# A change to a kernel

A Trainium2 kernel in raw Bass. Each change is traced through the code before it is run; then its result is given, and at the end why.

## The inputs

From the reference program:

~~~python
kernel_name = 'mk_decoder_preln_d4_seqx_r8_38d19d'
~~~

The reference program's inputs, by name, type and shape:

~~~text
x: float32 [32, 64, 256]
ctx_2048: float32 [32, 64, 256]
mask_Bx1xSxS_fk0: float32 [32, 1, 64, 64]
L0_attn_Wq: float32 [256, 256]
L0_attn_bq: float32 [256]
L0_attn_Wk: float32 [256, 256]
L0_attn_bk: float32 [256]
L0_attn_Wv: float32 [256, 256]
L0_attn_bv: float32 [256]
L0_attn_Wo: float32 [256, 256]
L0_attn_bo: float32 [256]
L0_xattn_w: float32 [256]
L0_xattn_u: float32 [256]
L0_ffn_w_gate: float32 [1024, 256]
L0_ffn_w_up: float32 [1024, 256]
L0_ffn_w_down: float32 [256, 1024]
L1_attn_wq: float32 [256, 256]
L1_attn_wk: float32 [256, 64]
L1_attn_wv: float32 [256, 64]
L1_attn_wo: float32 [256, 256]
L1_xattn_Wq: float32 [256, 256]
L1_xattn_Wg: float32 [256, 256]
L1_xattn_bg: float32 [256]
L1_xattn_Wkv: float32 [512, 256]
L1_xattn_Wo: float32 [256, 256]
L1_ffn_w1: float32 [704, 256]
L1_ffn_w2: float32 [704, 256]
L1_ffn_w3: float32 [256, 704]
L2_attn_Win: float32 [1024, 256]
L2_attn_Wconv: float32 [512, 1, 4]
L2_attn_bconv: float32 [512]
L2_attn_Wx: float32 [160, 512]
L2_attn_Wdt: float32 [512, 128]
L2_attn_bdt: float32 [512]
L2_attn_Wout: float32 [256, 512]
L2_attn_A_log: float32 [512, 16]
L2_attn_D: float32 [512]
L2_xattn_Wq: float32 [256, 256]
L2_xattn_Wk: float32 [256, 256]
L2_xattn_Wv: float32 [256, 256]
L2_xattn_Wo: float32 [256, 256]
L2_xattn_gate: float32 [1, 32, 1, 1]
L2_ffn_gate_W_packed: int32 [2048, 128]
L2_ffn_gate_scales: float32 [2048, 8]
L2_ffn_up_W_packed: int32 [2048, 128]
L2_ffn_up_scales: float32 [2048, 8]
L2_ffn_down_W_packed: int32 [256, 1024]
L2_ffn_down_scales: float32 [256, 64]
L3_attn_Wqkv: float32 [8192, 256]
L3_attn_Wz: float32 [4096, 256]
L3_attn_Wb: float32 [32, 256]
L3_attn_Wa: float32 [32, 256]
L3_attn_conv_w: float32 [8192, 4]
L3_attn_dt_bias: float32 [32]
L3_attn_A_log: float32 [32]
L3_attn_norm_w: float32 [128]
L3_attn_Wout: float32 [256, 4096]
L3_xattn_decay: float32 []
L3_xattn_W_in: float32 [256, 256]
L3_xattn_b_in: float32 [256]
L3_xattn_W_out: float32 [256, 256]
L3_xattn_b_out: float32 [256]
L3_xattn_gamma: float32 [256]
L3_xattn_beta: float32 [256]
L3_ffn_gate_w: float32 [256, 32]
L3_ffn_wg: float32 [32, 256, 96]
L3_ffn_wu: float32 [32, 256, 96]
L3_ffn_wd: float32 [32, 96, 256]
L3_ffn_sg: float32 [256, 192]
L3_ffn_su: float32 [256, 192]
L3_ffn_sd: float32 [192, 256]
~~~

## The kernel

This version passes the check below. Parts that the changes do not touch are left out, as marked.

~~~python
from contextlib import ExitStack
import numpy as np
import concourse.bass as bass
from concourse import mybir
F32 = mybir.dt.float32
BF16 = mybir.dt.bfloat16
I32 = mybir.dt.int32
ALU = mybir.AluOpType
ACT = mybir.ActivationFunctionType
AX = mybir.AxisListType
P = 128
B, S, D = 32, 64, 256
TOK = B * S
NT = TOK // P
BPT = P // S
DC = D // P
CH = 512
NCH = TOK // CH
TPC = CH // P
# ... lines 20 to 22 left out
def flat(ap):
    return ap.rearrange("p a b -> p (a b)")
def tile_of(t, i):
    return flat(t[:, bass.ds(i, 1), :])
def bc(ap, n):
    return ap.unsqueeze(2).broadcast_to([ap.shape[0], ap.shape[1], n])
def bcm(ap, n):
    return ap.unsqueeze(1).broadcast_to([ap.shape[0], n, ap.shape[1]])
# ... lines 31 to 33 left out
    def sb(self, name, shape, dt=F32):
        return self.ctx.enter_context(self.nc.sbuf_tensor(f"{self.tag}_{name}", shape, dt))
    def ps(self, name, shape, dt=F32):
        return self.ctx.enter_context(self.nc.psum_tensor(f"{self.tag}_{name}", shape, dt))
    def sem(self, *names):
        s = [self.ctx.enter_context(self.nc.semaphore(f"{self.tag}_{n}")) for n in names]
        self.ctx.callback(self.zero, s)
        return s[0] if len(s) == 1 else s
# ... lines 42 to 44 left out
            def _(sp):
                for sem in sems:
                    sp.sem_clear(sem)
# ... lines 48 to 59 left out
            def _(sp):
                sp.dma_start(g.ident[:, :], ident).then_inc(x_loaded, 16)
                sp.dma_start(g.X[:, :, :], xv).then_inc(x_loaded, 16)
                sp.sem_inc(cx_free, 1)
                with nc.sync.Fori(0, NCH) as i:
                    sp.wait_ge(cx_free, 1)
                    sp.sem_inc(cx_free, -1)
                    sp.dma_start(cx[:, :, :], cv[:, bass.ds(i * TPC, TPC), :]).then_inc(cx_loaded, 16)
            @block.tensor
            def _(pe):
                pe.wait_ge(x_loaded, 32)
                pe.sem_inc(t_free, 1)
                with nc.tensor.Fori(0, NCH) as i:
                    pe.wait_ge(cx_loaded, 16)
                    pe.sem_inc(cx_loaded, -16)
                    pe.wait_ge(t_free, 1)
                    pe.sem_inc(t_free, -1)
                    for c in range(DC):
                        for j in range(TPC):
                            mm = pe.transpose(pt[c][:, j * P:(j + 1) * P], cx[:, j, c * P:(c + 1) * P], g.ident[:, :])
                    mm.then_inc(t_ready, 1)
            @block.scalar
            def _(act):
                with nc.scalar.Fori(0, NCH) as i:
                    act.wait_ge(t_ready, 1)
                    act.sem_inc(t_ready, -1)
                    act.sem_inc(cx_free, 1)
                    act.activation(g.CT[:, 0, bass.ds(i * CH, CH)], pt[0][:, :], ACT.Copy)
                    act.activation(g.CT[:, 1, bass.ds(i * CH, CH)], pt[1][:, :], ACT.Copy).then_inc(t_free, 1)
            @block.gpsimd
            def _(pool):
                pool.memset(g.ones[:, :], 1.0)
                pool.memset(g.eps[:, :], LN_EPS)
# ... lines 93 to 123 left out
            def _(act):
                act.preload_act_table_set("natural_log_exp_and_others")
                for i in range(NCH):
                    tiles = slice(i * TPC, (i + 1) * TPC)
                    act.wait_ge(stats_ready, 1)
                    act.sem_inc(stats_ready, -1)
                    act.activation(rs[:, tiles], mv[:, tiles, 1], ACT.Ln, bias=g.eps[:, 0:1])
                    act.drain()
                    act.activation(rs[:, tiles], rs[:, tiles], ACT.Exp, scale=-0.5).then_inc(rstd_ready, 1)
                for i in range(NCH):
                    act.wait_ge(t0_ready, 1)
                    act.sem_inc(t0_ready, -1)
                    act.activation(g.XT[:, 0, i * CH:(i + 1) * CH], pt[:, i, 0, :], ACT.Copy)
            @block.tensor
            def _(pe):
                for i in range(NCH):
                    pe.wait_ge(xn_ready, 1)
                    pe.sem_inc(xn_ready, -1)
                    for c in range(DC):
                        for j in range(TPC):
                            src = g.XN[:, i * TPC + j, c * P:(c + 1) * P] if step == 1 else g.XN[:, i * TPC + j, c::2]
                            mm = pe.transpose(pt[:, i, c, j * P:(j + 1) * P], src, g.ident[:, :])
                        mm.then_inc(t0_ready if c == 0 else t1_ready, 1)
def attention(nc, g, tag, w, hd, scale, rope=False, bias=False, mask_dram=None, gate=None):
    H = D // hd
    R = 32 // hd
    PP = R // 2
    SW = DC * R * S
# ... lines 152 to 156 left out
    with ExitStack() as ctx:
# ... lines 158 to 161 left out
        wo = s.sb("wo", [P, DC, D])
# ... lines 163 to 171 left out
        xs = s.sb("xs", [P, DC, P])
# ... lines 173 to 183 left out
        ob = s.sb("ob", [P, DC, P])
        oT = s.sb("oT", [P, DC, P])
        psc = s.ps("psc", [P, 4, CH])
        ptr = s.ps("ptr", [P, 2, CH])
# ... lines 188 to 200 left out
        nl = 16 * (len(consts) + (mask_dram is not None))
        heads = lambda t: t.rearrange("p r (h k) -> p r h k", k=S)
        rows = lambda t: t.rearrange("p (c s) -> p c s", s=S)
        def take(eng, sem, n=1):
# ... lines 205 to 218 left out
        with nc.Block() as block:
            @block.sync
            def _(sp):
                for dst, name in consts:
                    sp.dma_start(dst[tuple(slice(None) for _ in dst.shape)], w[name]).then_inc(w_loaded, 16)
                if mask_dram is not None:
                    sp.dma_start(mall[:, :, :], mask_dram.rearrange("(t b) o q k -> (b o q) t k", b=BPT)).then_inc(w_loaded, 16)
# ... lines 226 to 263 left out
                def project(i, wt, chunks, src, done):
                    take(pe, pm_free)
                    for n, c in enumerate(chunks):
                        for kc in range(DC):
                            mm = pe.matmul(pm[:, n * P:(n + 1) * P], wt[:, kc, c * P:(c + 1) * P],
                                           src[:, kc, bass.ds(i * P, P)], start=kc == 0, stop=kc == DC - 1)
                    mm.then_inc(done, 1)
# ... lines 271 to 480 left out
            def _(dve):
# ... lines 482 to 535 left out
                def divide(p):
                    take(dve, rs_ready)
                    ps = po[:, 0, :].rearrange("p (c t) -> p c t", c=DC)
# ... lines 539 to 597 left out
def l0_xattn(nc, g, a):
    layer_norm(nc, g, "0x")
    with ExitStack() as ctx:
# ... lines 601 to 606 left out
        loaded, pre_ready, exp_ready, yT_ready, t_ready, t_free = s.sem(
            "loaded", "pre_ready", "exp_ready", "yT_ready", "t_ready", "t_free")
        by_batch = lambda t: t[:, 0:TOK].rearrange("p (b t) -> p b t", t=S)
        with nc.Block() as block:
            @block.sync
            def _(sp):
                sp.dma_start(wu[:, :, :], a["wkv_wu"]).then_inc(loaded, 16)
            @block.vector
            def _(dve):
# ... lines 616 to 618 left out
                for c in range(DC):
# ... lines 620 to 656 left out
                    for n in range(NCH):
                        dve.wait_ge(t_ready, 1)
                        dve.sem_inc(t_ready, -1)
                        xs = g.X[:, n * TPC:(n + 1) * TPC, c * P:(c + 1) * P]
                        dve.tensor_tensor(xs, xs, pt[:, n, :].rearrange("p (j d) -> p j d", d=P), ALU.add)
            @block.scalar
            def _(act):
                for c in range(DC):
                    act.wait_ge(pre_ready, 1)
                    act.sem_inc(pre_ready, -1)
                    act.activation(a2[:, :], a2[:, :], ACT.Exp)
                    act.activation(e2[:, :], e2[:, :], ACT.Exp).then_inc(exp_ready, 1)
                    act.wait_ge(pre_ready, 1)
                    act.sem_inc(pre_ready, -1)
                    act.activation(e1[:, :], e1[:, :], ACT.Exp)
                    act.activation(no[:, :], no[:, :], ACT.Exp).then_inc(exp_ready, 1)
            @block.tensor
            def _(pe):
                for c in range(DC):
                    pe.wait_ge(yT_ready, 1)
                    pe.sem_inc(yT_ready, -1)
                    for n in range(NCH):
                        for j in range(TPC):
                            t0 = (n * TPC + j) * P
                            mm = pe.transpose(pt[:, n, j * P:(j + 1) * P], yT[:, t0:t0 + P], g.ident[:, :])
                        mm.then_inc(t_ready, 1)
def bit_ffn(nc, g, tag, wg_d, wu_d, wd_d, hidden, add_eps):
    HP = -(-hidden // (2 * P)) * 2 * P
    HC, HW = HP // P, HP // 2
    with ExitStack() as ctx:
        s = Scope(nc, ctx, tag)
        wf = [s.sb(f"wf{k}", [P, DC * HP]) for k in range(3)]
        wq = [s.sb(f"wq{k}", [P, DC * HP], BF16) for k in range(3)]
# ... lines 690 to 712 left out
        py = s.ps("py", [P, D])
        (w_loaded, asum_ready, total_ready, wq_ready, xq_ready, px_ready, xqT_ready, gate_ready, up_ready, sc_ready,
         e_ready, hq_ready, ph_ready, hqT_ready, y_ready) = s.sem(
# ... lines 716 to 727 left out
        with nc.Block() as block:
            @block.sync
            def _(sp):
                for t, d in zip(wf, (wg_d, wu_d, wd_d)):
                    sp.dma_start(t[:, :], d.rearrange("p a b -> p (a b)")).then_inc(w_loaded, 16)
            @block.vector
            def _(dve):
                dve.tensor_copy(identb[:, :], g.ident[:, :])
                dve.wait_ge(w_loaded, 48)
                for k in range(3):
                    last = dve.tensor_reduce(asum[:, k:k + 1], wf[k][:, :], AX.X, ALU.add, apply_absolute_value=True)
                last.then_inc(asum_ready, 1)
# ... lines 740 to 748 left out
                for k in range(3):
                    last = dve.tensor_scalar(wq[k][:, :], wf[k][:, :], -1.0, None, ALU.max)
                last.then_inc(wq_ready, 1)
                with nc.vector.Fori(0, NT) as i:
# ... lines 753 to 775 left out
                    dve.wait_ge(y_ready, 1)
                    dve.sem_inc(y_ready, -1)
                    xr = tile_of(g.X, i)
                    dve.scalar_tensor_tensor(xr, py[:, :], gs[:, 3:4], xr, ALU.mult, ALU.add)
            @block.scalar
            def _(act):
                act.preload_act_table_set("silu_and_others")
                with nc.scalar.Fori(0, NT) as i:
                    act.wait_ge(px_ready, 1)
                    act.sem_inc(px_ready, -1)
                    act.activation(xqT[:, :], px[:, :], ACT.Copy).then_inc(xqT_ready, 1)
# ... lines 787 to 790 left out
                    act.activation(e[:, :].rearrange("p (a b) -> p a b", a=2), pg[:, :, 0:HW], ACT.Silu,
                                   scale=gs[:, 0:1]).then_inc(e_ready, 1)
                    act.wait_ge(ph_ready, 1)
                    act.sem_inc(ph_ready, -1)
                    act.activation(hqT[:, :], ph[:, :], ACT.Copy).then_inc(hqT_ready, 1)
            @block.tensor
            def _(pe):
                pe.wait_ge(asum_ready, 1)
                pe.sem_inc(asum_ready, -1)
                pe.matmul(pw[:, 0:3], g.ones[:, :], asum[:, 0:3], start=True, stop=True).then_inc(total_ready, 1)
                pe.wait_ge(wq_ready, 1)
                pe.sem_inc(wq_ready, -1)
                with nc.tensor.Fori(0, NT) as i:
# ... lines 804 to 810 left out
                    for dst, w, done in ((pg, wq[0], gate_ready), (pu, wq[1], up_ready)):
                        for n in range(2):
                            for kc in range(DC):
                                mm = pe.matmul(dst[:, n, 0:HW], xqT[:, kc * P:(kc + 1) * P],
                                               w[:, kc * HP + n * HW:kc * HP + (n + 1) * HW], start=kc == 0, stop=kc == DC - 1)
                        mm.then_inc(done, 1)
                    pe.wait_ge(hq_ready, 1)
                    pe.sem_inc(hq_ready, -1)
                    for c in range(HC):
                        mm = pe.transpose(ph[:, c * P:(c + 1) * P], hq[:, c * P:(c + 1) * P], identb[:, :])
                    mm.then_inc(ph_ready, 1)
                    pe.wait_ge(hqT_ready, 1)
                    pe.sem_inc(hqT_ready, -1)
                    for c in range(HC):
                        mm = pe.matmul(py[:, :], hqT[:, c * P:(c + 1) * P], wq[2][:, c * D:(c + 1) * D], start=c == 0,
                                       stop=c == HC - 1)
                    mm.then_inc(y_ready, 1)
def l0_ffn(nc, g, a):
    layer_norm(nc, g, "0f")
    bit_ffn(nc, g, "f0", a["l0f_wg"], a["l0f_wu"], a["l0f_wd"], 1024, True)
def l1_ffn(nc, g, a):
    layer_norm(nc, g, "1f")
# ... lines 833 to 865 stand in the diff
                for dst, n in loads:
# ... lines 867 to 977 stand in the diff
    IC = DI // P
    TH = TOK // 2
    BH = TH // S
    HN = TH // CH
    with ExitStack() as ctx:
        s = Scope(nc, ctx, "ssm")
        win = s.sb("win", [P, DC, 2 * DI])
        wx = s.sb("wx", [P, IC, R + 2 * N])
        wdt = s.sb("wdt", [P, DI])
        wout = s.sb("wout", [P, IC, D])
        al = s.sb("al", [P, N, IC])
        vec = s.sb("vec", [P, K + 4, IC])
        hs = s.sb("hs", [P, IC, TH])
        zs = s.sb("zs", [P, IC, TH])
        dtu = s.sb("dtu", [P, IC, TH])
        yy = s.sb("yy", [P, IC, TH])
        dt = g.XN[:, :, :].rearrange("p (c n) d -> p c (n d)", c=IC)
        bcn = [s.sb(f"bcn{k}", [P, 2, TH]) for k in range(2)]
# ... lines 996 to 1003 left out
        py = psum[:, 2, :].rearrange("p (a b) -> p a b", a=2)
        (w_loaded, a_exp, p_ready, raw_ready, raw_free, pre_ready, e_ready, hz_ready, dtin_ready, bc_ready, bc_stored,
         bcn_loaded, bcn_free, z_ready, z_free, hc_ready, hc_free, abs_ready, ln_ready, dt_ready, acol_ready, acol_free, da_ready, da_free, ub_ready,
         ub_free, y_ready, o_ready, o_free, bcs_free) = s.sem(
# ... lines 1008 to 1010 left out
        bcn_loaded = [bcn_loaded, s.sem("bcn_loaded1")]
        loads = [(win, "ssm_win"), (wx, "ssm_wx"), (wdt, "ssm_wdt"), (wout, "ssm_wout"), (al, "ssm_al"), (vec, "ssm_vec")]
# ... lines 1013 to 1015 left out
        with nc.Block() as block:
            @block.sync
            def _(sp):
                for dst, n in loads:
                    sp.dma_start(dst[tuple(slice(None) for _ in dst.shape)], a[n]).then_inc(w_loaded, 16)
                sp.sem_inc(bcn_free, 2)
                for half in range(2):
# ... lines 1023 to 1029 left out
                    with nc.sync.Fori(0, N // 2) as n2:
                        for k in range(2):
                            sp.wait_ge(bcn_free, 1)
                            sp.sem_inc(bcn_free, -1)
                            sp.dma_start(bcn[k][:, :, :], bct[bass.ds(n2 * 2 + k, 1), :, :].broadcast_to([P, 2, TH])).then_inc(bcn_loaded[k], 16)
            @block.tensor
            def _(pe):
                pe.wait_ge(w_loaded, 16 * len(loads))
                pe.sem_inc(raw_free, 2)
                pe.sem_inc(o_free, 2)
                for half in range(2):
                    for oc in range(2 * IC):
# ... lines 1042 to 1047 left out
                        for n in range(HN):
                            t0 = half * TH + n * CH
# ... lines 1050 to 1052 left out
                        mm.then_inc(p_ready if oc < IC else z_ready, 1)
# ... lines 1054 to 1089 left out
                    pe.wait_ge(y_ready, 1)
                    pe.sem_inc(y_ready, -1)
                    for j in range(TH // P):
# ... lines 1093 to 1097 left out
                        mm.then_inc(o_ready, 1)
            @block.scalar
            def _(act):
                act.wait_ge(w_loaded, 16 * len(loads))
                act.activation(al[:, :, :], al[:, :, :], ACT.Exp).then_inc(a_exp, 1)
                for half in range(2):
                    for oc in range(IC):
                        act.wait_ge(pre_ready, 1)
                        act.sem_inc(pre_ready, -1)
                        act.activation(hs[:, oc, :], da[oc % 2][:, :], ACT.Silu, bias=vec[:, K, oc:oc + 1]).then_inc(e_ready, 1)
                    act.drain().then_inc(hz_ready, 1)
                    for oc in range(IC):
                        act.wait_ge(z_ready, 1)
                        act.sem_inc(z_ready, -1)
                        act.activation(zs[:, oc, :], pp[:, oc % 2, :], ACT.Silu).then_inc(z_free, 1)
                    act.preload_act_table_set("natural_log_exp_and_others")
                    for oc in range(IC):
# ... lines 1115 to 1118 left out
                        act.activation(ub[oc % 2][:, :], ub[oc % 2][:, :], ACT.Ln, bias=g.ones[:, 0:1]).then_inc(ln_ready, 1)
                    act.wait_ge(dt_ready, 1)
                    act.sem_inc(dt_ready, -1)
                    with nc.scalar.Fori(0, N // 2) as n2:
                        for k in range(2):
                            act.wait_ge(acol_ready, 1)
                            act.sem_inc(acol_ready, -1)
                            for c in range(IC):
                                act.wait_ge(da_free, 1)
                                act.sem_inc(da_free, -1)
                                mm = act.activation(nb(da[c % 2][:, :])[:, :, 1:S], nb(dt[:, c, :])[:, :, 1:S], ACT.Exp,
                                                    scale=acol[k][:, c:c + 1])
                                mm.then_inc(da_ready, 1)
            @block.gpsimd
            def _(pool):
                for half in range(2):
                    pool.wait_ge(dt_ready, 1)
                    pool.sem_inc(dt_ready, -1)
                    with nc.gpsimd.Fori(0, N // 2) as n2:
                        for k in range(2):
                            pool.wait_ge(acol_free, 1)
                            pool.sem_inc(acol_free, -1)
                            pool.tensor_copy(acol[k][:, :], tile_of(al, n2 * 2 + k)).then_inc(acol_ready, 1)
# ... lines 1142 to 1148 left out
            def _(dve):
# ... lines 1150 to 1153 left out
                for half in range(2):
                    for oc in range(IC):
# ... lines 1156 to 1163 left out
                        for k in range(1, K):
                            dve.drain()
                            last = dve.scalar_tensor_tensor(nb(acc)[:, :, k:S], nb(src)[:, :, 0:S - k], tap(K - 1 - k, oc),
# ... lines 1167 to 1231 left out
                    for j in range(TH // P):
                        dve.wait_ge(o_ready, 1)
                        dve.sem_inc(o_ready, -1)
                        xr = g.X[:, half * (NT // 2) + j, :]
                        dve.tensor_tensor(xr, xr, py[:, j % 2, 0:D], ALU.add).then_inc(o_free, 1)
def l2_ffn(nc, g, a):
    layer_norm(nc, g, "2f", step=2)
    H = 2048
    HC = H // P
    with ExitStack() as ctx:
        s = Scope(nc, ctx, "nv")
        wg = s.sb("wg", [P, 2, H])
        wu = s.sb("wu", [P, 2, H])
        wd = s.sb("wd", [P, 2, H])
        pk = s.sb("pk", [P, H], I32)
# ... lines 1247 to 1256 left out
        py = s.ps("py", [P, TPC, 512])
        (w_loaded, w_free, w_ready, g_ready, u_ready, sq_ready, z_ready, th_ready, it_ready, it_free, y_ready, y_free) = s.sem(
            "w_loaded", "w_free", "w_ready", "g_ready", "u_ready", "sq_ready", "z_ready", "th_ready", "it_ready",
            "it_free", "y_ready", "y_free")
        with nc.Block() as block:
            @block.sync
            def _(sp):
                for n in ("g", "u", "d"):
                    sp.wait_ge(w_free, 1)
                    sp.sem_inc(w_free, -1)
                    sp.dma_start(pk[:, :], a[f"nv_{n}_packed"]).then_inc(w_loaded, 16)
                    sp.dma_start(scl[:, :], a[f"nv_{n}_scales"]).then_inc(w_loaded, 16)
# ... lines 1269 to 1316 left out
            def _(act):
                act.preload_act_table_set("exp_and_others")
                with nc.scalar.Fori(0, NCH) as i:
                    for n in range(HC):
                        q = n % 2
                        act.wait_ge(g_ready, 1)
                        act.sem_inc(g_ready, -1)
                        act.activation(sq[q][:, :], pg[:, q, :], ACT.Square).then_inc(sq_ready, 1)
                        act.wait_ge(z_ready, 1)
                        act.sem_inc(z_ready, -1)
                        act.activation(sq[q][:, :], sq[q][:, :], ACT.Tanh, scale=0.7978845608028654).then_inc(th_ready, 1)
# ... lines 1328 to 1354 left out
def l3_attn(nc, g, a):
    layer_norm(nc, g, "3a")
    NKH, K, H = 16, 4, 32
    NS = TPC * 2
    NL = 6
    NSTEP = NKH * NCH
    WC = DC * 4 * P
    OZ, OT = WC, WC + DC * 2 * P
# ... lines 1363 to 1373 left out
        wo = [s.sb(f"wo{k}", [P, 2, D]) for k in range(2)]
# ... lines 1375 to 1393 left out
        kp_ = s.sb("kp", [P, NS, S])
# ... lines 1395 to 1417 left out
        w_loaded, wo_loaded = [w0_loaded, w1_loaded], [wo0_loaded, wo1_loaded]
        loads = [(wab, "dn_wab"), (rw, "dn_rows"), (nw, "dn_norm"), (msk, "dn_masks"), (lt, "dn_later")]
        nl = 16 * len(loads)
# ... lines 1421 to 1423 left out
        two = lambda t: t[:, :].rearrange("p (j h) -> p j h", h=2)
# ... lines 1425 to 1427 left out
        def take(eng, sem, n=1):
# ... lines 1429 to 1440 left out
            def _(sp):
                for dst, n in loads:
                    sp.dma_start(dst[tuple(slice(None) for _ in dst.shape)], a[n]).then_inc(c_loaded, 16)
                sp.sem_inc(w_free, 2)
                sp.sem_inc(wo_free, 2)
                with nc.sync.Fori(0, NKH // 2) as kh2:
                    for u in range(2):
                        row = a["dn_w"][bass.ds(kh2 * 2 + u, 1), :, :]
                        take(sp, w_free)
                        sp.dma_start(w[u][:, :], row[:, :, 0:WALL].rearrange("a p n -> (a p) n")).then_inc(w_loaded[u], 16)
                        take(sp, wo_free)
                        sp.dma_start(flat(wo[u][:, :, :]), row[:, :, WALL:WALL + 2 * D].rearrange("a p n -> (a p) n")).then_inc(wo_loaded[u], 16)
# ... lines 1453 to 1470 left out
                def project(i, gi, bank):
                    wp = w[i // NCH % 2][:, 0:WC].rearrange("p (c n) -> p c n", c=DC)
                    q = i % NCH
                    for kc in range(DC):
                        mm = pe.matmul(bank[:, :], wp[:, kc, gi * P:(gi + 1) * P], g.XT[:, kc, q * CH:(q + 1) * CH],
                                       start=kc == 0, stop=kc == DC - 1)
                    mm.then_inc(p_ready, 1)
# ... lines 1478 to 1824 left out
def l3_xattn(nc, g, a):
    layer_norm(nc, g, "3x")
    with ExitStack() as ctx:
        s = Scope(nc, ctx, "lk")
        wi = s.sb("wi", [P, DC, D])
        wo = s.sb("wo", [P, DC, D])
# ... lines 1831 to 1845 left out
        py = s.ps("py", [P, D])
        loaded, dexp, p_ready, xi_ready, xi_free, mr_ready, y_ready, mv_ready, rs_ready = s.sem(
            "loaded", "dexp", "p_ready", "xi_ready", "xi_free", "mr_ready", "y_ready", "mv_ready", "rs_ready")
        loads = [(wi, "lk_wi"), (wo, "lk_wo"), (bi, "lk_bi"), (bo, "lk_bo"), (gb, "lk_gb"), (dec, "lk_decay")]
        with nc.Block() as block:
            @block.sync
            def _(sp):
                for dst, n in loads:
                    sp.dma_start(dst[tuple(slice(None) for _ in dst.shape)], a[n]).then_inc(loaded, 16)
# ... lines 1855 to 1873 left out
            def _(act):
                act.wait_ge(loaded, 16 * len(loads))
                act.activation(dec[:, :], dec[:, :], ACT.Exp, scale=-1.0).then_inc(dexp, 1)
                for oc in range(DC):
# ... lines 1878 to 1882 left out
                    act.activation(xi[:, :], pp[:, :, :].rearrange("p a b -> p (a b)"), ACT.Identity,
                                   bias=bi[:, oc:oc + 1]).then_inc(xi_ready, 1)
# ... lines 1885 to 1892 left out
            def _(dve):
# ... lines 1894 to 1917 left out
                with nc.vector.Fori(0, NT) as i:
                    for c in range(DC):
                        last = dve.tensor_copy(mr[:, c, :].rearrange("p (b t) -> p b t", t=S),
# ... lines 1921 to 1938 left out
def l3_ffn(nc, g, a):
    layer_norm(nc, g, "3f")
    E, F, EA = 32, 96, 34
    SH = 2 * F
    G = 26
    NCB, LAG = 6, 2
    with ExitStack() as ctx:
# ... lines 1946 to 1961 left out
        py = s.ps("py", [P, TPC, CH])
# ... lines 1963 to 1966 left out
        w_loaded = [s.sem(f"w{k}_loaded") for k in range(G)]
# ... lines 1968 to 1973 left out
        loads = [(n, k) for n in range(NCH) for k in range(G) if weighted[k]]
# ... lines 1975 to 1980 left out
        with nc.Block() as block:
# ... lines 1982 to 1996 left out
            def _(pe):
# ... lines 1998 to 2003 left out
                def gate_up(m):
                    n, k = divmod(m, G)
                    if n == 0:
                        pe.wait_ge(w_loaded[k], 16)
                    if m >= 2:
                        pe.wait_ge(hh_ready, m - 1)
                    for half, dst, done in ((0, pg, g_ready), (1, pu, u_ready)):
                        for kc in range(DC):
                            at = (kc * 2 + half) * P
# ... lines 2013 to 2015 left out
                def down(m):
# ... lines 2017 to 2027 left out
                    mm.then_inc(y_ready, 1)
                def turn():
# ... lines 2030 to 2042 left out
            def _(act):
                act.wait_ge(sc_ready, 1)
                act.activation(sc[:, :, 0:E], py[:, 0, :].rearrange("p (t e) -> p t e", e=E), ACT.Exp, scale=-1.0)
                act.drain().then_inc(exp_ready, 1)
# ... lines 2047 to 2054 left out
                for n in range(NCH):
                    act.wait_ge(ct_ready, n + 1)
                    act.activation(cwT[:, n * CH:(n + 1) * CH], py[0:E, n, :], ACT.Copy).then_inc(cT_ready, 1)
# ... lines 2058 to 2061 left out
            def _(pool):
                for j, (n, k) in enumerate(loads):
                    m = n * G + k
                    pool.wait_ge(hh_ready, m + 1)
                    pool.wait_ge(cb_loaded[j % NCB], want[n, k])
                    if m >= 3:
                        pool.wait_ge(y_ready, m - 2)
                    pool.tensor_tensor(hw[m % 3][:, :], hh[m % 3][:, :], cb[j % NCB][:, :], ALU.mult).then_inc(hw_ready, 1)
                    pool.drain().then_inc(cb_free, 1)
            @block.vector
            def _(dve):
                dve.wait_ge(exp_ready, 1)
# ... lines 2074 to 2098 left out
                dve.tensor_tensor(cw[:, :, :], sc[:, :, 0:E], bc(sm[:, :], E), ALU.mult).then_inc(cw_ready, 1)
                def add(n):
                    dve.wait_ge(y_ready, (n + 1) * G)
                    for j in range(TPC):
                        t = n * TPC + j
                        last = dve.tensor_tensor(g.X[:, t, :], g.X[:, t, :], py[:, j, 0:D], ALU.add)
                    last.then_inc(y_free, 1)
                for m in range(M):
# ... lines 2107 to 2109 left out
                    if m >= 3:
                        dve.wait_ge(y_ready, m - 2)
# ... lines 2112 to 2117 left out
def build_program(nc, a, out):
    with ExitStack() as ctx:
        g = Core()
        s = Scope(nc, ctx, "core")
        g.X = s.sb("X", [P, NT, D])
        g.XN = s.sb("XN", [P, NT, D])
        g.XT = s.sb("XT", [P, DC, TOK])
        g.CT = s.sb("CT", [P, DC, TOK])
        g.ident = s.sb("ident", [P, P])
        g.ones = s.sb("ones", [P, P])
        g.eps = s.sb("eps", [P, 1])
        stored = s.sem("stored")
# ... lines 2130 to 2133 left out
        with nc.Block() as block:
            @block.sync
            def _(sp):
                sp.dma_start(out.rearrange("(t b) s d -> (b s) t d", b=BPT), g.X[:, :, :]).then_inc(stored, 16)
                sp.wait_ge(stored, 16)
def kp(w):
    w = np.asarray(w)
    return np.ascontiguousarray(w.reshape(w.shape[0] // P, P, w.shape[1]).transpose(1, 0, 2))
# ... lines 2142 to 2144 left out
def cols(v):
    return np.ascontiguousarray(np.asarray(v).reshape(-1, P).T)
def rope_table(hd):
    inv = (1.0 / 10000.0 ** (np.arange(0, hd, 2, dtype=np.float32) / hd)).astype(np.float32)
    f = np.arange(S).astype(np.float32)[:, None] * inv[None, :]
    c, n = np.cos(f), np.sin(f)
    t = np.stack([np.concatenate([c, c], 1), np.concatenate([-n, n], 1)], 0).astype(np.float32)
    return np.tile(t.transpose(2, 0, 1), (P // hd, 1, 1))
def rotated(w, hd):
    n = w.shape[-1]
    return w.reshape(-1, n // hd, 2, hd // 2)[:, :, ::-1, :].reshape(-1, n)
def head_masks(hd):
    p = np.arange(P)
    km = ((p[:, None] % 32) // hd == np.arange(32 // hd)[None, :]).astype(np.float32)
    j = 2 * np.arange(32 // hd // 2)[None, :, None] + (p // S)[:, None, None]
    om = (np.arange(32)[None, None, :] // hd == j).astype(np.float32)
    return km, om
def more_layout(a, i):
    a["wkv_wu"] = np.stack([cols(i["L0_xattn_w"]), cols(i["L0_xattn_u"])], 1)
    a["l0f_wg"], a["l0f_wu"], a["l0f_wd"] = kp(i["L0_ffn_w_gate"].T), kp(i["L0_ffn_w_up"].T), kp(i["L0_ffn_w_down"].T)
    hp = 768
    pad = lambda w: np.pad(w.T, ((0, 0), (0, hp - w.shape[0])))
# ... lines 2167 to 2175 stand in the diff
    cv = i["L2_attn_Wconv"][:, 0, :]
    a["ssm_vec"] = np.stack([cols(cv[:, k]) for k in range(4)] + [cols(i["L2_attn_bconv"])] * 2
                            + [cols(i["L2_attn_bdt"]), cols(i["L2_attn_D"])], 1)
    a["nv_g_packed"], a["nv_u_packed"] = i["L2_ffn_gate_W_packed"].T, i["L2_ffn_up_W_packed"].T
    a["nv_d_packed"] = kp(i["L2_ffn_down_W_packed"].T).reshape(P, -1)
    a["nv_g_scales"], a["nv_u_scales"] = (np.repeat(i[f"L2_ffn_{n}_scales"].T, 16, axis=0) for n in ("gate", "up"))
    a["nv_d_scales"] = kp(np.repeat(i["L2_ffn_down_scales"].T, 16, axis=0)).reshape(P, -1)
    wq, z, wo, cw = i["L3_attn_Wqkv"], i["L3_attn_Wz"], i["L3_attn_Wout"], i["L3_attn_conv_w"]
    packed = []
    for h in range(16):
        at = [2048 + h * P + np.arange(P), h * P + np.arange(P)] + [4096 + (2 * h + v) * P + np.arange(P) for v in (0, 1)]
        n = 2 * h * P + np.arange(2 * P)
        packed.append(np.concatenate([kp(wq[np.concatenate(at)].T).reshape(P, -1), kp(z[n].T).reshape(P, -1)]
                                     + [cw[x] for x in at] + [kp(wo[:, n].T).reshape(P, -1)], 1))
    a["dn_w"] = np.stack(packed)
    a["dn_wab"] = kp(np.concatenate([i["L3_attn_Wa"], i["L3_attn_Wb"]], 0).T)
    a["dn_rows"] = np.stack([rows(i["L3_attn_dt_bias"]), rows(i["L3_attn_A_log"])], 1)
    a["dn_norm"] = np.stack([i["L3_attn_norm_w"], np.full(P, 1e-6, np.float32)], 1)
    p, t = np.arange(P)[:, None] % S, np.arange(S)[None, :]
# ... lines 2195 to 2204 left out
    F, G = 96, 26
    over = G * P - 2 * F - 32 * F
    join = lambda routed, shared: np.pad(np.concatenate([shared, routed.transpose(1, 0, 2).reshape(D, -1)], 1), ((0, 0), (0, over)))
    wg, wu = (join(i[f"L3_ffn_w{n}"], i[f"L3_ffn_s{n}"]).reshape(DC, P, G, P) for n in "gu")
# ... lines 2209 to 2213 left out
    for hd in (16, 8):
# ... lines 2215 to 2246 left out
~~~

## The check

Each version is built for the chip and then run in the instruction-level simulator with its race detector on. The run must end, and the outputs must be finite and agree with the reference within bounds. A version can fail by a data race, a semaphore race, a deadlock, NaN or inf, wrong values, a read of memory that it has not written, or a refusal by the build. The simulator fills memory that was never written with NaN and refuses most reads of bytes that still belong to an earlier tile.

## Change 1, to the kernel above

~~~diff
--- before.py
+++ after.py
@@ -833,33 +833,38 @@
     bit_ffn(nc, g, "f1", a["l1f_wg"], a["l1f_wu"], a["l1f_wd"], 704, False)
 def l1_xattn(nc, g, a):
     layer_norm(nc, g, "1x")
-    hd, HPC, EPS = 16, P // 16, 1e-6
-    KW = P + HPC
+    EPS = 1e-6
     with ExitStack() as ctx:
         s = Scope(nc, ctx, "lin")
         wq, wg, wo = [s.sb(n, [P, DC, D]) for n in ("wq", "wg", "wo")]
         wkv = s.sb("wkv", [P, DC, 2 * D])
-        bg = s.sb("bg", [1, D])
-        kvmask = s.sb("kvmask", [P, KW])
-        xs = s.sb("xs", [P, 2, DC, P])
-        qk = s.sb("qk", [P, 2, D])
-        vb = s.sb("vb", [P, DC, KW])
-        kvm = s.sb("kvm", [P, BPT, DC, KW])
-        ge = s.sb("ge", [P, D])
-        z = s.sb("z", [P, DC, HPC])
-        ob = s.sb("ob", [P, D])
-        oT = s.sb("oT", [P, D])
-        pq = s.ps("pq", [P, D])
-        pk = s.ps("pk", [P, 2 * D])
-        pkv = s.ps("pkv", [P, BPT, 512])
-        pa = s.ps("pa", [P, 512])
-        ptr = s.ps("ptr", [P, D])
-        py = s.ps("py", [P, 2 * D])
-        (w_loaded, xs_free, xs_ready, q_ready, k_ready, min_ready, exp_ready, gexp_ready, f_ready, kv_ready, kvm_ready,
-         a_ready, o_ready, ot_ready, oT_ready, y_ready, y_added) = s.sem(
-            "w_loaded", "xs_free", "xs_ready", "q_ready", "k_ready", "min_ready", "exp_ready", "gexp_ready", "f_ready",
-            "kv_ready", "kvm_ready", "a_ready", "o_ready", "ot_ready", "oT_ready", "y_ready", "y_added")
-        loads = [(wq, "lin_wq"), (wg, "lin_wg"), (wo, "lin_wo"), (wkv, "lin_wkv"), (bg, "lin_bg"), (kvmask, "lin_mask")]
+        bg = s.sb("bg", [P, DC])
+        same = s.sb("same", [P, P])
+        qT = [s.sb(f"qT{k}", [P, DC, CH]) for k in range(2)]
+        eg = [s.sb(f"eg{k}", [P, DC, CH]) for k in range(2)]
+        oT = [s.sb(f"oT{k}", [P, DC, CH]) for k in range(2)]
+        fe = [s.sb(f"fe{k}", [P, CH]) for k in range(3)]
+        fr = [s.sb(f"fr{k}", [P, CH]) for k in range(3)]
+        kk = [s.sb(f"kk{k}", [P, D]) for k in range(3)]
+        vb = [s.sb(f"vb{k}", [P, DC, 2 * P]) for k in range(3)]
+        kvm = s.sb("kvm", [P, TPC, DC, BPT, 2 * P])
+        rc = [s.sb(f"rc{k}", [P, CH]) for k in range(2)]
+        pr = [s.ps(f"pr{k}", [P, CH]) for k in range(3)]
+        pkv = s.ps("pkv", [P, DC, BPT, 2 * P])
+        pn = s.ps("pn", [P, CH])
+        pd = s.ps("pd", [P, CH])
+        py = s.ps("py", [P, 2, D])
+        (w_loaded, bg_ready, ones_ready, job_ready, fe_ready, f_ready, v_ready, eg_ready, ks_ready, kvm_ready, a_ready,
+         den_ready, rc_ready, o_ready, y_ready, y_added) = s.sem(
+            "w_loaded", "bg_ready", "ones_ready", "job_ready", "fe_ready", "f_ready", "v_ready", "eg_ready", "ks_ready",
+            "kvm_ready", "a_ready", "den_ready", "rc_ready", "o_ready", "y_ready", "y_added")
+        pr_free = [s.sem(f"pr{k}_free") for k in range(3)]
+        loads = [(wq, "lin_wq"), (wg, "lin_wg"), (wkv, "lin_wkv"), (bg, "lin_bg"), (same, "lin_same"), (wo, "lin_wo")]
+        nl = 16 * len(loads)
+        JOBS = [("Q", 0), ("Q", 1), ("G", 0), ("G", 1), ("K", 0), ("K", 1), ("K", 2), ("K", 3)]
+        turn = {(n, j): n * len(JOBS) + i for n in range(NCH) for i, j in enumerate(JOBS)}
+        def feature(n, j):
+            return n * 6 + (j[1] if j[0] == "Q" else 2 + j[1])
         with nc.Block() as block:
             @block.sync
             def _(sp):
@@ -867,111 +872,194 @@
                     sp.dma_start(dst[tuple(slice(None) for _ in dst.shape)], a[n]).then_inc(w_loaded, 16)
             @block.gpsimd
             def _(pool):
-                with nc.gpsimd.Fori(0, NT) as i:
-                    pool.wait_ge(xs_free, 1)
-                    pool.sem_inc(xs_free, -1)
-                    pool.tensor_copy(xs[:, 0, :, :], g.XT[:, :, bass.ds(i * P, P)])
-                    pool.tensor_copy(xs[:, 1, :, :], g.CT[:, :, bass.ds(i * P, P)]).then_inc(xs_ready, 1)
+                for k in range(3):
+                    last = pool.memset(vb[k][:, :, P:2 * P], 1.0)
+                last.then_inc(ones_ready, 1)
             @block.tensor
             def _(pe):
-                pe.wait_ge(w_loaded, 16 * len(loads))
-                pe.sem_inc(xs_free, 1)
-                with nc.tensor.Fori(0, NT) as i:
-                    pe.wait_ge(xs_ready, 1)
-                    pe.sem_inc(xs_ready, -1)
-                    for oc in range(DC):
-                        for kc in range(DC):
-                            mm = pe.matmul(pq[:, oc * P:(oc + 1) * P], wq[:, kc, oc * P:(oc + 1) * P], xs[:, 0, kc, :],
+                pe.wait_ge(w_loaded, nl)
+                def job(n, kind, c):
+                    i = turn[n, (kind, c)]
+                    bank = pr[i % 3]
+                    if i >= 3:
+                        pe.wait_ge(pr_free[i % 3], i // 3)
+                    for kc in range(DC):
+                        if kind == "K":
+                            t0 = (n * TPC + c) * P
+                            mm = pe.matmul(bank[:, :], g.CT[:, kc, t0:t0 + P], wkv[:, kc, :], start=kc == 0, stop=kc == DC - 1)
+                        else:
+                            w = wq if kind == "Q" else wg
+                            mm = pe.matmul(bank[:, :], w[:, kc, c * P:(c + 1) * P], g.XT[:, kc, n * CH:(n + 1) * CH],
                                            start=kc == 0, stop=kc == DC - 1)
-                    for kc in range(DC):
-                        mm = pe.matmul(pk[:, :], xs[:, 1, kc, :], wkv[:, kc, :], start=kc == 0, stop=kc == DC - 1)
-                    mm.then_inc(k_ready, 1)
-                    for kc in range(DC):
-                        pe.matmul(py[:, D:2 * D], xs[:, 0, kc, :], wg[:, kc, :], start=kc == 0, stop=False)
-                    pe.matmul(py[:, D:2 * D], g.ones[0:1, :], bg[:, :], start=False, stop=True).then_inc(q_ready, 1)
-                    pe.wait_ge(f_ready, 1)
-                    pe.sem_inc(f_ready, -1)
+                    mm.then_inc(job_ready, 1)
+                def summary(n, j):
+                    t = n * TPC + j
+                    pe.wait_ge(f_ready, feature(n, ("K", j)) + 1)
+                    pe.wait_ge(v_ready, t + 1)
+                    if t:
+                        pe.wait_ge(kvm_ready, t)
                     for c in range(DC):
                         for b in range(BPT):
                             r = slice(b * S, (b + 1) * S)
-                            mm = pe.matmul(pkv[:, b, c * KW:(c + 1) * KW], qk[r, 1, c * P:(c + 1) * P], vb[r, c, :],
+                            mm = pe.matmul(pkv[:, c, b, :], kk[t % 3][r, c * P:(c + 1) * P], vb[t % 3][r, c, :],
                                            start=True, stop=True, tile_position=(b * S, 0))
-                    mm.then_inc(kv_ready, 1)
-                    pe.wait_ge(kvm_ready, 1)
-                    pe.sem_inc(kvm_ready, -1)
-                    for c in range(DC):
+                    mm.then_inc(ks_ready, 1)
+                def attend(n, c):
+                    if c == 0:
+                        pe.wait_ge(kvm_ready, TPC * (n + 1))
+                    if 2 * n + c:
+                        pe.wait_ge(o_ready, 2 * n + c)
+                    for j in range(TPC):
                         for b in range(BPT):
-                            mm = pe.matmul(pa[b * S:(b + 1) * S, c * KW:(c + 1) * KW],
-                                           qk[:, 0, c * P + b * S:c * P + (b + 1) * S], kvm[:, b, c, :],
-                                           start=True, stop=True, tile_position=(0, b * S))
+                            at = slice(j * P + b * S, j * P + (b + 1) * S)
+                            pe.matmul(pn[:, at], kvm[:, j, c, b, 0:P], qT[n % 2][:, c, at], start=True, stop=True)
+                            mm = pe.matmul(pd[:, at], kvm[:, j, c, b, P:2 * P], qT[n % 2][:, c, at], start=True, stop=True)
                     mm.then_inc(a_ready, 1)
-                    pe.wait_ge(o_ready, 1)
-                    pe.sem_inc(o_ready, -1)
-                    for c in range(DC):
-                        mm = pe.transpose(ptr[:, c * P:(c + 1) * P], ob[:, c * P:(c + 1) * P], g.ident[:, :])
-                    mm.then_inc(ot_ready, 1)
-                    pe.wait_ge(oT_ready, 1)
-                    pe.sem_inc(oT_ready, -1)
-                    for c in range(DC):
-                        mm = pe.matmul(py[:, 0:D], oT[:, c * P:(c + 1) * P], wo[:, c, :], start=c == 0, stop=c == DC - 1)
+                def project(n, h):
+                    if h == 0:
+                        pe.wait_ge(o_ready, 2 * n + 2)
+                    if 2 * n + h:
+                        pe.wait_ge(y_added, 2 * n + h)
+                    for k in range(2):
+                        t0 = (2 * h + k) * P
+                        for c in range(DC):
+                            mm = pe.matmul(py[:, k, :], oT[n % 2][:, c, t0:t0 + P], wo[:, c, :], start=c == 0, stop=c == DC - 1)
                     mm.then_inc(y_ready, 1)
-                    pe.wait_ge(y_added, 1)
-                    pe.sem_inc(y_added, -1)
-                    pe.sem_inc(xs_free, 1)
+                for n in range(NCH + 1):
+                    new, old = n < NCH, n >= 1
+                    if new:
+                        job(n, "Q", 0)
+                        job(n, "Q", 1)
+                    if old:
+                        attend(n - 1, 0)
+                    if new:
+                        job(n, "G", 0)
+                        job(n, "G", 1)
+                    if old:
+                        attend(n - 1, 1)
+                    if new:
+                        job(n, "K", 0)
+                        job(n, "K", 1)
+                        summary(n, 0)
+                    if old:
+                        project(n - 1, 0)
+                    if new:
+                        job(n, "K", 2)
+                        summary(n, 1)
+                    if old:
+                        project(n - 1, 1)
+                    if new:
+                        job(n, "K", 3)
+                        summary(n, 2)
+                        summary(n, 3)
+            @block.scalar
+            def _(act):
+                act.preload_act_table_set("natural_log_exp_and_others")
+                act.wait_ge(bg_ready, 1)
+                act.wait_ge(ones_ready, 1)
+                def job(n, kind, c):
+                    i = turn[n, (kind, c)]
+                    bank = pr[i % 3]
+                    act.wait_ge(job_ready, i + 1)
+                    if kind == "G":
+                        act.activation(eg[n % 2][:, c, :], bank[:, :], ACT.Exp, bias=bg[:, c:c + 1], scale=-1.0).then_inc(eg_ready, 1)
+                        act.drain().then_inc(pr_free[i % 3], 1)
+                        return
+                    f = feature(n, (kind, c))
+                    w = CH if kind == "Q" else D
+                    if f >= 3:
+                        act.wait_ge(f_ready, f - 2)
+                    act.activation(fe[f % 3][:, 0:w], bank[:, 0:w], ACT.Exp)
+                    act.activation(fr[f % 3][:, 0:w], bank[:, 0:w], ACT.Relu).then_inc(fe_ready, 1)
+                    if kind == "K":
+                        t = n * TPC + c
+                        if t >= 3:
+                            act.wait_ge(ks_ready, t - 2)
+                        act.activation(vb[t % 3][:, :, 0:P], bank[:, D:2 * D].rearrange("p (c d) -> p c d", c=DC), ACT.Copy).then_inc(v_ready, 1)
+                    act.drain().then_inc(pr_free[i % 3], 1)
+                def inverse(n, c):
+                    k = 2 * n + c
+                    act.wait_ge(den_ready, k + 1)
+                    act.activation(rc[c][:, :], rc[c][:, :], ACT.Ln)
+                    act.drain()
+                    act.activation(rc[c][:, :], rc[c][:, :], ACT.Exp, scale=-1.0).then_inc(rc_ready, 1)
+                for n in range(NCH + 1):
+                    new, old = n < NCH, n >= 1
+                    if new:
+                        job(n, "Q", 0)
+                        job(n, "Q", 1)
+                        job(n, "G", 0)
+                    if old:
+                        inverse(n - 1, 0)
+                    if new:
+                        job(n, "G", 1)
+                        job(n, "K", 0)
+                    if old:
+                        inverse(n - 1, 1)
+                    if new:
+                        job(n, "K", 1)
+                        job(n, "K", 2)
+                        job(n, "K", 3)
             @block.vector
             def _(dve):
-                dve.wait_ge(w_loaded, 16 * len(loads))
-                dve.memset(vb[:, :, P:KW], 1.0)
-                with nc.vector.Fori(0, NT) as i:
-                    dve.wait_ge(k_ready, 1)
-                    dve.sem_inc(k_ready, -1)
-                    dve.tensor_scalar(qk[:, 0, :], pq[:, 0:D], 0.0, None, ALU.min)
-                    dve.tensor_scalar(qk[:, 1, :], pk[:, 0:D], 0.0, None, ALU.min).then_inc(min_ready, 1)
-                    dve.tensor_copy(vb[:, :, 0:P], pk[:, D:2 * D].rearrange("p (c d) -> p c d", c=DC))
-                    dve.wait_ge(exp_ready, 1)
-                    dve.sem_inc(exp_ready, -1)
-                    dve.scalar_tensor_tensor(qk[:, 0, :], pq[:, 0:D], 0.0, qk[:, 0, :], ALU.max, ALU.add)
-                    dve.scalar_tensor_tensor(qk[:, 1, :], pk[:, 0:D], 0.0, qk[:, 1, :], ALU.max, ALU.add).then_inc(f_ready, 1)
-                    dve.wait_ge(gexp_ready, 1)
-                    dve.sem_inc(gexp_ready, -1)
-                    dve.tensor_scalar(ge[:, :], ge[:, :], 1.0, None, ALU.add)
-                    dve.drain()
-                    dve.reciprocal(ge[:, :], ge[:, :])
-                    dve.wait_ge(kv_ready, 1)
-                    dve.sem_inc(kv_ready, -1)
-                    for b in range(BPT):
-                        last = dve.tensor_tensor(kvm[:, b, :, :], pkv[:, b, 0:DC * KW].rearrange("p (c k) -> p c k", c=DC),
-                                                 bcm(kvmask[:, :], DC), ALU.mult)
+                dve.wait_ge(w_loaded, nl)
+                dve.tensor_scalar(bg[:, :], bg[:, :], -1.0, None, ALU.mult).then_inc(bg_ready, 1)
+                def features(n, kind, c):
+                    f = feature(n, (kind, c))
+                    w = CH if kind == "Q" else D
+                    dst = qT[n % 2][:, c, :] if kind == "Q" else kk[(n * TPC + c) % 3][:, :]
+                    dve.wait_ge(fe_ready, f + 1)
+                    dve.scalar_tensor_tensor(dst, fe[f % 3][:, 0:w], 1.0, fr[f % 3][:, 0:w], ALU.min, ALU.add).then_inc(f_ready, 1)
+                def mask(n, j):
+                    dve.wait_ge(ks_ready, n * TPC + j + 1)
+                    for c in range(DC):
+                        last = dve.tensor_tensor(kvm[:, j, c, :, :].rearrange("p b (w d) -> p (b w) d", w=2),
+                                                 pkv[:, c, :, :].rearrange("p b (w d) -> p (b w) d", w=2),
+                                                 bcm(same[:, :], 2 * BPT), ALU.mult)
                     last.then_inc(kvm_ready, 1)
-                    dve.wait_ge(a_ready, 1)
-                    dve.sem_inc(a_ready, -1)
-                    av = pa[:, 0:DC * KW].rearrange("p (c k) -> p c k", c=DC)
-                    dve.tensor_scalar(z[:, :, :], av[:, :, P:KW], EPS, None, ALU.add)
-                    dve.drain()
-                    dve.reciprocal(flat(z[:, :, :]), flat(z[:, :, :]))
-                    dve.drain()
-                    for c in range(DC):
-                        dve.tensor_tensor(ob[:, c * P:(c + 1) * P].rearrange("p (h d) -> p h d", d=hd),
-                                          av[:, c, 0:P].rearrange("p (h d) -> p h d", d=hd), bc(z[:, c, :], hd), ALU.mult)
-                    dve.drain()
-                    dve.tensor_tensor(ob[:, :], ob[:, :], ge[:, :], ALU.mult).then_inc(o_ready, 1)
-                    dve.wait_ge(y_ready, 1)
-                    dve.sem_inc(y_ready, -1)
-                    xr = tile_of(g.X, i)
-                    dve.tensor_tensor(xr, xr, py[:, 0:D], ALU.add).then_inc(y_added, 1)
-            @block.scalar
-            def _(act):
-                act.preload_act_table_set("exp_and_others")
-                with nc.scalar.Fori(0, NT) as i:
-                    act.wait_ge(min_ready, 1)
-                    act.sem_inc(min_ready, -1)
-                    act.activation(qk[:, :, :], qk[:, :, :], ACT.Exp).then_inc(exp_ready, 1)
-                    act.wait_ge(q_ready, 1)
-                    act.sem_inc(q_ready, -1)
-                    act.activation(ge[:, :], py[:, D:2 * D], ACT.Exp, scale=-1.0).then_inc(gexp_ready, 1)
-                    act.wait_ge(ot_ready, 1)
-                    act.sem_inc(ot_ready, -1)
-                    act.activation(oT[:, :], ptr[:, :], ACT.Copy).then_inc(oT_ready, 1)
+                def gates(n):
+                    dve.wait_ge(eg_ready, 2 * n + 2)
+                    dve.tensor_scalar(flat(eg[n % 2][:, :, :]), flat(eg[n % 2][:, :, :]), 1.0, None, ALU.add)
+                def denominator(n, c):
+                    dve.wait_ge(a_ready, 2 * n + c + 1)
+                    dve.scalar_tensor_tensor(rc[c][:, :], pd[:, :], EPS, eg[n % 2][:, c, :], ALU.add, ALU.mult).then_inc(den_ready, 1)
+                def divide(n, c):
+                    dve.wait_ge(rc_ready, 2 * n + c + 1)
+                    dve.tensor_tensor(oT[n % 2][:, c, :], pn[:, :], rc[c][:, :], ALU.mult).then_inc(o_ready, 1)
+                def add(n, h):
+                    dve.wait_ge(y_ready, 2 * n + h + 1)
+                    t = n * TPC + 2 * h
+                    dve.tensor_tensor(g.X[:, t:t + 2, :], g.X[:, t:t + 2, :], py[:, :, :], ALU.add).then_inc(y_added, 1)
+                for n in range(NCH + 1):
+                    new, old = n < NCH, n >= 1
+                    if new:
+                        features(n, "Q", 0)
+                        features(n, "Q", 1)
+                    if old:
+                        denominator(n - 1, 0)
+                    if new:
+                        gates(n)
+                    if old:
+                        divide(n - 1, 0)
+                        denominator(n - 1, 1)
+                    if new:
+                        features(n, "K", 0)
+                        features(n, "K", 1)
+                    if old:
+                        divide(n - 1, 1)
+                    if new:
+                        mask(n, 0)
+                    if old:
+                        add(n - 1, 0)
+                    if new:
+                        features(n, "K", 2)
+                        mask(n, 1)
+                    if old:
+                        add(n - 1, 1)
+                    if new:
+                        features(n, "K", 3)
+                        mask(n, 2)
+                        mask(n, 3)
 def l2_attn(nc, g, a):
     layer_norm(nc, g, "2a")
     DI, N, K, R = 512, 16, 4, 128
@@ -2167,9 +2255,9 @@
     a["l1f_wg"], a["l1f_wu"] = kp(pad(i["L1_ffn_w1"])), kp(pad(i["L1_ffn_w2"]))
     a["l1f_wd"] = kp(np.pad(i["L1_ffn_w3"].T, ((0, hp - i["L1_ffn_w3"].shape[1]), (0, 0))))
     a["lin_wq"], a["lin_wg"], a["lin_wo"] = kp(i["L1_xattn_Wq"].T), kp(i["L1_xattn_Wg"].T), kp(i["L1_xattn_Wo"].T)
-    a["lin_wkv"], a["lin_bg"] = kp(i["L1_xattn_Wkv"].T), i["L1_xattn_bg"].reshape(1, -1)
-    p, c = np.arange(P)[:, None] // 16, np.arange(P + 8)[None, :]
-    a["lin_mask"] = np.where(c < P, c // 16 == p, c - P == p).astype(np.float32)
+    a["lin_wkv"], a["lin_bg"] = kp(i["L1_xattn_Wkv"].T), cols(i["L1_xattn_bg"])
+    p, c = np.arange(P)[:, None] // 16, np.arange(P)[None, :] // 16
+    a["lin_same"] = (c == p).astype(np.float32)
     a["ssm_win"], a["ssm_wx"] = kp(i["L2_attn_Win"].T), kp(i["L2_attn_Wx"].T)
     a["ssm_wdt"], a["ssm_wout"] = i["L2_attn_Wdt"].T, kp(i["L2_attn_Wout"].T)
     a["ssm_al"] = i["L2_attn_A_log"].reshape(4, P, 16).transpose(1, 2, 0)
~~~

### Trace

1. The diff, hunk by hunk.
- Hunk 1: new buffers in `l1_xattn`. SBUF: `bg` [P,2], `same` [P,128], `qT`/`eg`/`oT` ×2, `fe`/`fr`/`kk`/`vb` ×3, `kvm` [P,4,2,2,256], `rc` ×2. PSUM: `pr0..2` [P,512], `pkv` [P,DC,BPT,256], `pn`, `pd`, `py` [P,2,256]. New counting semaphores, plus `turn` and `feature`.
- Hunk 2: the `Fori` loops become unrolled pipelines over n = 0..4. GpSimd only sets the ones half of `vb`. The transposes, `xs` and all `sem_inc(..., -1)` lines go; every wait is now on a running total.
- Hunk 3: host layout; `lin_bg` becomes `cols(...)` [128,2], `lin_same` a [128,128] head mask.

2. Space. PSUM, at 2 KiB per bank: `pr` 3 × 2048 B, `pkv` 2·2·256·4 = 4096 B, `pn`, `pd`, `py` 2048 B each. Total 16384 B, exactly 8 banks. SBUF per partition: core 4 × 16 KiB + about 1 KiB = 65; weights 6 + 4; `qT`/`eg`/`oT` 24; `fe`/`fr` 12; `kk` 3; `vb` 6; `kvm` 16; `rc` 4; `same` 0.5. About 141 KiB, far under 208.

3. Does `pkv` keep the two row tiles apart? The write is `pe.matmul(pkv[:, c, b, :], kk[t % 3][r, ...], vb[t % 3][r, c, :], start=True, stop=True, tile_position=(b * S, 0))`. The byte offset of [c, b] is (c·2 + b)·1024.
- c=0, b=0: 0..1023, first bank, PE rows 0-63.
- c=0, b=1: 1024..2047, first bank, PE rows 64-127.
- c=1, b=0 and b=1: both in the second bank.
Both outputs cover all 128 partitions, since the stationary operand has 128 columns. `b` is the inner loop, so the two matmuls are adjacent, and `summary` has its waits only above the loops.

4. What did the old layout do? `pkv` was [P, BPT, 512] and the write was `pkv[:, b, c * KW:(c + 1) * KW]`: offset b·2048, one bank per row tile, padded from 272 to 512 columns. The new shape puts `c` on the bank and `b` inside it, so that separation is gone.

5. Does queue order cover it? The Trainium skill, "TensorE: Matmul & The Clock Gate", states that matmuls start and end in program order but that those in distinct row groups run concurrently, a few ns apart. The Trainium skill, "PSUM — Partial Sum Buffer", states that different row tiles may not access one bank at the same time, that software has to synchronise them, and that two such writes of four or more fp32 columns raise the collision error. Here each write has 256 columns and no wait or drain lies between them. This is a bank conflict in `summary(0, 0)` and in all 16 calls, on every schedule. The `start=True` of b=1 clears bits only, and nothing accumulates, so the written-bits add no second fault.

6. `pr` ring. `turn` = 8n + position; PE and ACT both issue jobs Q0, Q1, G0, G1, K0..K3. Job 3 waits `pr_free[0]` ≥ 1 (job 0's drain), job 16 waits `pr_free[1]` ≥ 5 (jobs 1, 4, 7, 10, 13), job 31 waits `pr_free[1]` ≥ 10 (job 28). Only ACT reads `pr`, after `job_ready` ≥ i+1, and `act.drain().then_inc(pr_free[i % 3], 1)` releases it. Closed.

7. `fe`/`fr`, `kk`, `vb`. f runs 0..5 for n=0 and 18..23 for n=3, in the same order on ACT and DVE. ACT reuses slot f%3 after `f_ready` ≥ f−2, which is feature f−3 finished. `vb[t % 3]` waits `ks_ready` ≥ t−2. Is `kk[t % 3]` overwritten while `summary(t−3)` reads it? `features` waits only `fe_ready`. For t=3 the DVE has passed `mask(0,1)` (`ks_ready` ≥ 2). For t=4 and 5 it has passed `mask(0,3)` (≥ 4). For t=6 it has passed `mask(1,0)` (≥ 5), and summary 3 needs 4. The mask waits cover each case. The ones half of `vb` reaches PE through `ones_ready` → ACT → `v_ready`; only the last memset increments, and the three memsets use the same partitions on each core.

8. `pkv`, `kvm`, `pn`, `pd`, `py`. `summary(t)` waits `kvm_ready` ≥ t, so mask t−1 has left `pkv`. `mask(n, j)` overwrites `kvm[:, j]` after `ks_ready`, and PE issues `summary(n,0)` after `attend(n−1,1)`, whose matmuls finish first. `attend` k waits `o_ready` ≥ k: divide k−1 finished, and it followed `rc_ready`, hence `den_ready`, so `pd` is free too. `project` waits `o_ready` ≥ 2n+2 and `y_added` ≥ 2n+h. In `attend` all matmuls use 128 rows, so there is no row tiling there.

9. Same-engine hazards on DVE. `gates(n)` rewrites `eg[n % 2]` with no drain or increment, and `denominator(n, 0)` reads it one iteration later. In between, `divide(n−1,0)` increments `o_ready`, and later DVE waits depend on it through PE; for n=0, `features(0,K,0)` increments `f_ready` → `ks_ready` → `mask(0,0)`. The chain passes through later DVE completions. `rc[c]`: `divide(n−1,c)` → `o_ready` → `attend` → `a_ready` → `denominator(n,c)`. `eg[n % 2]` rewritten by ACT at G(n,0): PE issued `attend(n−1,0)` before, waiting `o_ready` ≥ 2n−2, which covers chunk n−2. `inverse` has `act.drain()` between Ln and Exp.

10. Deadlock? Iteration n=1. PE: Q0, Q1, attend(0,0), G0, G1, then attend(0,1) needs `o_ready` ≥ 1. ACT: Q0, Q1, G0, inverse(0,0) (needs `den_ready` 1, given after `features(1,Q,1)` and `a_ready` 1), G1. DVE: `gates(1)` needs `eg_ready` ≥ 4, given by ACT's G1, which needs job 11, issued before attend(0,1). Then `divide(0,0)` gives `o_ready` 1. ACT's K0 precedes `inverse(0,1)`; PE issues K0 after attend(0,1). DVE `features(1,K,1)` needs ACT K1, after `inverse(0,1)`, which needs `denominator(0,1)`, earlier on DVE. `summary(1,1)` needs `mask(1,0)`, after `divide(0,1)`; `project(0,1)` needs `add(0,0)`. n=4 holds only the old steps. No cycle.

11. Values. min(exp x, 1) + relu x equals exp(min(x,0)) + max(x,0). The gate uses exp(−x − bg) with `bg` negated on DVE. `rc` = 1/((den + EPS)(1 + e)), with a positive Ln argument. The ones half times `same` gives, for each output row, the head's sum of q·Σk, matching the old `z`. Each DVE instruction has one PSUM input, and `bank[:, :]` takes 512 columns, one bank. The arithmetic agrees with the old version.

12. Weighing. Counts, space and values close. The one fault is that of steps 3 to 5: row tiles (0,0) and (64,0) write the same `pkv` bank back to back with nothing between them, a separation the passing layout had. It is met at the first `summary` call regardless of schedule. The forecast is a PSUM bank conflict, reported as a race; a builder refusal of the same pair is the lesser possibility, and a pass would need the conflict to go unreported.

Verdict before the run: it fails with a data race (chance of passing: 17 in 100).

### Result

The version failed with a data race.

~~~text
PsumBankConflict: PSUM bank conflict (core 0): PE WRITE(lin_pkv) and the earlier PE WRITE(lin_pkv) both use PSUM bank 3, partitions 0-31, and nothing orders them: the earlier instruction is PE instruction #3425 and engine PE is only synchronized with PE instructions through #3422. PSUM collision: two Tensor Engine matmuls from different row tiles (stationary operands at SBUF partitions 0 and 64, tiling mode 64x128) write the same PSUM bank quadrant (partitions 0-127 and 0-127) without ordering. The PE array runs different row tiles of one tiling mode concurrently; on trn2 this is NRT error 1004 (PSUM_COLLISION) at 4 or more fp32 columns per matmul and silently wrong sums at 1-2 columns.
Prior Instruction I-3369 :  PE Matmult wait:S[lin_v_ready]>=1 out=[dt.float32@lin_pkv_set:[[1024, 128], [1, 256]]] in=[dt.float32@lin_vb0_set:[[512, 64], [1, 256]], dt.float32@lin_kk0_set:[[256, 64], [1, 128]]] start_tensor_calc=True stop_tensor_calc=True tile_size=(64, 128) tile_position=(0, 0) 
Current Instruction I-3370 :  PE Matmult out=[dt.float32@lin_pkv_set+256:[[1024, 128], [1, 256]]] in=[dt.float32@lin_vb0_set+32768:[[512, 64], [1, 256]], dt.float32@lin_kk0_set+16384:[[256, 64], [1, 128]]] start_tensor_calc=True stop_tensor_calc=True tile_size=(64, 128) tile_position=(64, 0) 
~~~

## Trying a fix

Steps 3 to 5 found this fault. The current write, I-3370 at `lin_pkv_set+256` with tile position (64, 0), is c=0, b=1; the earlier I-3369 at (0, 0) is c=0, b=0. Both use bank 3, and PE is synchronized only through #3422, before #3425.

~~~diff
--- before.py
+++ after.py
@@ -848,8 +848,8 @@
         kk = [s.sb(f"kk{k}", [P, D]) for k in range(3)]
         vb = [s.sb(f"vb{k}", [P, DC, 2 * P]) for k in range(3)]
-        kvm = s.sb("kvm", [P, TPC, DC, BPT, 2 * P])
+        kvm = s.sb("kvm", [P, TPC, BPT, DC, 2 * P])
         rc = [s.sb(f"rc{k}", [P, CH]) for k in range(2)]
         pr = [s.ps(f"pr{k}", [P, CH]) for k in range(3)]
-        pkv = s.ps("pkv", [P, DC, BPT, 2 * P])
+        pkv = s.ps("pkv", [P, BPT, DC, 2 * P])
         pn = s.ps("pn", [P, CH])
         pd = s.ps("pd", [P, CH])
@@ -902,5 +902,5 @@
                         for b in range(BPT):
                             r = slice(b * S, (b + 1) * S)
-                            mm = pe.matmul(pkv[:, c, b, :], kk[t % 3][r, c * P:(c + 1) * P], vb[t % 3][r, c, :],
+                            mm = pe.matmul(pkv[:, b, c, :], kk[t % 3][r, c * P:(c + 1) * P], vb[t % 3][r, c, :],
                                            start=True, stop=True, tile_position=(b * S, 0))
                     mm.then_inc(ks_ready, 1)
@@ -913,6 +913,6 @@
                         for b in range(BPT):
                             at = slice(j * P + b * S, j * P + (b + 1) * S)
-                            pe.matmul(pn[:, at], kvm[:, j, c, b, 0:P], qT[n % 2][:, c, at], start=True, stop=True)
-                            mm = pe.matmul(pd[:, at], kvm[:, j, c, b, P:2 * P], qT[n % 2][:, c, at], start=True, stop=True)
+                            pe.matmul(pn[:, at], kvm[:, j, b, c, 0:P], qT[n % 2][:, c, at], start=True, stop=True)
+                            mm = pe.matmul(pd[:, at], kvm[:, j, b, c, P:2 * P], qT[n % 2][:, c, at], start=True, stop=True)
                     mm.then_inc(a_ready, 1)
                 def project(n, h):
@@ -1013,8 +1013,8 @@
                 def mask(n, j):
                     dve.wait_ge(ks_ready, n * TPC + j + 1)
-                    for c in range(DC):
-                        last = dve.tensor_tensor(kvm[:, j, c, :, :].rearrange("p b (w d) -> p (b w) d", w=2),
-                                                 pkv[:, c, :, :].rearrange("p b (w d) -> p (b w) d", w=2),
-                                                 bcm(same[:, :], 2 * BPT), ALU.mult)
+                    for b in range(BPT):
+                        last = dve.tensor_tensor(kvm[:, j, b, :, :].rearrange("p c (w d) -> p (c w) d", w=2),
+                                                 pkv[:, b, :, :].rearrange("p c (w d) -> p (c w) d", w=2),
+                                                 bcm(same[:, :], 2 * DC), ALU.mult)
                     last.then_inc(kvm_ready, 1)
                 def gates(n):
~~~

With `b` outermost, offset (b·2 + c)·1024 gives each row tile its own bank, and only one row tile ever writes it. `kvm` takes the same order, so `mask` still merges contiguous dimensions and `attend` reads the matching block. The shapes total the same bytes, and no wait or count moves. The risk is a wrongly swapped index or a later fault that the conflict hid; steps 6 to 11 hold for the waits and values, so a pass is likely. Chance of passing: 88 in 100.

The patched version passed the check.

The run confirms that one bank per row tile removes the conflict and that the swapped indices in `mask` and `attend` agree; the patched version was not run on a chip. The patch cures the fault: it adds no wait, and the pipeline and the space it takes stay as the change set them. A wait between the two row tiles' matmuls in `summary` would also mend it, at the cost of their overlap. The hunks were only tested together.

## Why change 1 failed

The rule that decides the case stands in the message and in the Trainium skill, "PSUM — Partial Sum Buffer": different row tiles of one tiling mode may not write one bank quadrant unless software orders them. Before the change, `[P, BPT, 512]` gave each `b` its own bank. A chip would be harmed too: that page reports error 1004 at four or more fp32 columns per matmul, and these have 256.

The trace in hindsight. The forecast before the run of change 1 was right. Step 3 decided it with the byte offsets, and step 5 supplied the rule on row tiles. Step 11's "Each DVE instruction has one PSUM input" should read at most one: `features` and `gates` read SBUF alone. The result settles step 12's two doubts: the build did not refuse the pair, and the conflict was reported. The patched version changes only the axis order of `pkv` and `kvm`, with the indices in `summary` and `attend` and the loop of `mask` to match, so its pass supports steps 2 and 6 to 11 in the simulator, not on a chip. Step 7's reliance on the last of three GpSimd memsets for `ones_ready` is untouched by the patch. The trace named no second fault, and none showed.

To carry over. When a change reorders the axes of a PSUM tensor written by matmuls with different row `tile_position`, or drops its padding, compute each write's byte offset and divide by 2048. Two row tiles of one tiling mode whose writes land in one bank and share a 32-partition quadrant need separate banks, separate quadrants, or something that orders the two writes, such as a wait between them.
